# Two-layer decoder with attention, recurrence, rotary cross-attention and mixture of experts

A Trainium2 kernel in Tile, and a series of changes to it. Each change is traced through the code, then its result is given.

The kernel runs four batches of 256 tokens through a first layer and a recurrence, then through cross-attention over 1857 keys and a top-two mixture of eight experts. Cross-attention is cut into 32 `Pair` objects of two heads each: `score` fills tiles of keys by 512 query columns, `maximum` and `exponential` form the softmax numerators, `weigh` accumulates the values in PSUM, and `finish` normalises, projects and adds to `xs`. Generators that yield between pieces are placed at numbered points by `put`, and `steps` traces them between the steps of the pairs. TensorE does matmuls and transposes into banks from `p1` and `bank`, while VectorE, ScalarE and GpSimd do the elementwise work on SBUF tiles drawn from tagged pools. Tile orders the engines from the tiles that each instruction reads and writes, and each tag's fixed slot count limits how many of its tiles exist at once.

## The inputs

The reference program's inputs, by name, type and shape:

~~~text
x: float32 [4, 256, 256]
ctx_2048: float32 [4, 1601, 256]
pos_BxS2: int32 [4, 1601]
itok_BxS_4096_4607: int32 [4, 256]
mask_BxS2_bk0: bool [4, 1601]
L0_attn_qn_g: float32 [256]
L0_attn_qn_b: float32 [256]
L0_attn_kvn_g: float32 [256]
L0_attn_kvn_b: float32 [256]
L0_attn_Wq: float32 [256, 256]
L0_attn_bq: float32 [256]
L0_attn_Wkv: float32 [256, 512]
L0_attn_bkv: float32 [512]
L0_attn_Wo: float32 [256, 256]
L0_attn_bo: float32 [256]
L0_attn_ln_g: float32 [16]
L0_attn_ln_b: float32 [16]
L0_ffn_w_fc: float32 [1024, 256]
L0_ffn_w_proj: float32 [256, 1024]
L1_attn_norm_scale: float32 [256]
L1_attn_conv_w: float32 [256, 1, 4]
L1_attn_conv_b: float32 [256]
L1_attn_in_proj_w: float32 [768, 256]
L1_attn_dt_bias: float32 [256]
L1_attn_head_mix: float32 [16, 16]
L1_attn_out_proj_w: float32 [256, 256]
L1_xattn_Wq: float32 [2048, 256]
L1_xattn_Wk: float32 [512, 256]
L1_xattn_Wv: float32 [512, 256]
L1_xattn_Wo: float32 [256, 2048]
L1_xattn_q_norm_w: float32 [128]
L1_xattn_k_norm_w: float32 [128]
L1_ffn_w_gate: float32 [256, 8]
L1_ffn_wi_0: float32 [8, 256, 128]
L1_ffn_wi_1: float32 [8, 256, 128]
L1_ffn_wo: float32 [8, 128, 256]
~~~

## The kernel

This version passes the check below. Parts that the changes do not touch are left out, as marked.

~~~python
import math
from contextlib import ExitStack
import numpy as np
import concourse.bass as bass
import concourse.tile as tile
from concourse import mybir
from concourse._compat import with_exitstack
F32 = mybir.dt.float32
I32 = mybir.dt.int32
ENGINES = (mybir.EngineType.PE, mybir.EngineType.DVE, mybir.EngineType.Activation, mybir.EngineType.Pool)
U8 = mybir.dt.uint8
BF16 = mybir.dt.bfloat16
AF = mybir.ActivationFunctionType
ALU = mybir.AluOpType
AX = mybir.AxisListType
PSUM = bass.MemoryType.PSUM
P = 128
B, S, D = 4, 256, 256
S2 = 1601
S2P = 1664
NC2 = 13
NKEY = S + S2
NCH = 15
NS = 12
H0, HD0 = 16, 16
NKV, REP, HD1 = 4, 4, 128
FF = 1024
NA = 3
NDB = 3
NROPE = 3
TERN = 20
SIDE = 24
SIDEN = 4
RATE = 1
START = (0, 3, 9, 15)
NE, ME = 8, 128
NEG = -1.0e30
SCALE1 = float(np.float32(1.0) / np.sqrt(HD1).astype(np.float32))
QCLIP = 128.0 - 1e-6
PI_LO = 3.1415925
ROUND = 12582912.0
TWO_PI = (6.28125, 1.9340515e-3, 1.2556275e-6)
def _constants():
    f = np.float32
    p = np.arange(P)
    c = {}
    c["ident"] = np.eye(P, dtype=f)
    c["tri"] = np.where(p[None, :] <= p[:, None], 0.0, NEG).astype(f)
    c["par"] = (p[:, None] // HD0 % 2 == np.arange(2)[None, :]).astype(f)
    def interleaved(ang):
        cos, sin = np.cos(ang.astype(np.float64)), np.sin(ang.astype(np.float64))
        return np.repeat(cos, 2, 1), np.stack([-sin, sin], -1).reshape(len(ang), -1)
    def halves(ang):
        cos, sin = np.cos(ang.astype(np.float64)), np.sin(ang.astype(np.float64))
        return np.concatenate([cos, cos], 1), np.concatenate([-sin, sin], 1)
    t = np.arange(S, dtype=f)[:, None]
    freq0 = (np.arange(0, HD0, 2, dtype=f) / f(HD0)) * np.log(f(30000.0))
    freq1 = f(1.0) / f(10000.0) ** (np.arange(0, 16, 2, dtype=f) / f(16))
    for n, (cc, ss) in (("r0", interleaved(t * freq0[None])), ("r1", halves(t * freq1[None]))):
# ... lines 60 to 89 left out
_COLS = ("qg", "qb", "kg", "kb", "ns", "cb", "w0", "w1", "w2", "w3")
_ROWS = {"bqkv": (0, 768), "bo": (768, 256), "dtb": (1024, 256), "qnw": (1280, 128), "knw": (1408, 128)}
NROW = 1536
@with_exitstack
def decoder_kernel(ctx: ExitStack, tc: tile.TileContext, at, t, out):
    nc = tc.nc
    V, A, G, T = nc.vector, nc.scalar, nc.gpsimd, nc.tensor
    const = ctx.enter_context(tc.tile_pool(name="const", bufs=1))
    small = ctx.enter_context(tc.tile_pool(name="small", bufs=2))
    wk = ctx.enter_context(tc.tile_pool(name="wk", bufs=1))
    fr = ctx.enter_context(tc.tile_pool(name="fr", bufs=1))
    psa = ctx.enter_context(tc.tile_pool(name="psa", bufs=1, space=PSUM))
    twos = ExitStack()
    pst = [twos.enter_context(tc.tile_pool(name="pst", bufs=1, space=PSUM))]
# ... lines 104 to 106 left out
    def uid():
        count[0] += 1
        return count[0]
    def p1(name):
        ring[0] += 1
        if psb and ring[0] % 3 == 0:
            return psb[0].tile([P, 512], F32, tag="one", name=name, bufs=2)
        return psa.tile([P, 512], F32, tag="one", name=name, bufs=4)
    def p2(name):
        if pst:
            w = pst[0].tile([P, 1024], F32, tag="two", name=name, bufs=2)
            return w, [w[:, 0:512], w[:, 512:1024]]
        return None, [p1(name + "l"), p1(name + "h")]
    def bank(tag, name):
        return psb[0].tile([P, 512], F32, tag=tag, name=name) if psb else p1(name)
    def second_part():
        twos.close()
        pst.clear()
        psb.append(ctx.enter_context(tc.tile_pool(name="psb", bufs=1, space=PSUM)))
    def fa(b, name, dt=F32):
        return fr.tile([P, 512], dt, tag=f"a{b}", name=name, bufs=NA)
    def fb(b, name):
        return fr.tile([P, 1024], F32, tag=f"b{b}", name=name, bufs=4)
    def db(name):
        return wk.tile([P, 1024], F32, tag="db", name=name, bufs=NDB)
    def sm(shape, tag, name, bufs=2, dt=F32):
        return small.tile(shape, dt, tag=tag, name=name, bufs=bufs)
    xs = [const.tile([P, 2, D], F32, tag=f"x{b}", name=f"x{b}") for b in range(B)]
    def load_x(b):
        nc.sync.dma_start(out=xs[b], in_=t["x"][b].rearrange("(j p) d -> p j d", p=P))
    n_const = t["consts"].shape[1]
    cst = const.tile([P, n_const], F32, tag="cst", name="cst")
    soon = at["ones"][0]
    def load_consts(lo, hi):
        nc.scalar.dma_start(out=cst[:, lo:hi], in_=t["consts"][:, lo:hi])
    load_x(0)
    load_consts(0, soon)
    def cc(name):
        o, n = at[name]
        return cst[:, o : o + n]
    ident = cc("ident")
    cols = const.tile([P, 22], F32, tag="cols", name="cols")
    nc.scalar.dma_start(out=cols, in_=t["cols"])
    def col(name, c):
        k = 2 * _COLS.index(name) + c
        return cols[:, k : k + 1]
    lng, lnb = cols[:, 20:21], cols[:, 21:22]
    qln = const.tile([P, 2, 2], F32, tag="qln", name="qln")
    nhalf = const.tile([P, 4], F32, tag="nhalf", name="nhalf")
    V.memset(nhalf, -0.5)
    hpi = const.tile([P, 1], F32, tag="hpi", name="hpi")
    V.memset(hpi, math.pi / 2)
    def row(r, name):
        o, n = _ROWS[name]
        nc.scalar.dma_start(out=r[:, 0:n], in_=t["rows"][:, o : o + n].to_broadcast([P, n]))
        return r[:, 0:n]
    def weight(w, name, k0, k1, n0, n1, eng=None):
        c, n = (k1 - k0) // P, n1 - n0
        w = w[:, 0 : c * n].rearrange("p (c n) -> p c n", c=c)
        (eng or nc.sync).dma_start(out=w, in_=t[name][k0:k1, n0:n1].rearrange("(c p) n -> p c n", p=P))
        return w
    def moments(xb, nm):
        mv = sm([P, 2, 2], "mv", f"mv_{nm}")
        for j in range(2):
            st = sm([P, 6], "bnst", f"st_{nm}{j}")
            V.bn_stats(st, xb[:, j, :])
            V.bn_aggr(mv[:, j, :], st)
        return mv
    def rsqrt(v, eps, nm, n=2):
        e = sm([P, n], f"rse{n}", f"rse_{nm}")
        V.tensor_scalar(e, v, eps, 1e-30, ALU.add, ALU.max)
        r = sm([P, n], f"rsr{n}", f"rsr_{nm}")
        G.tensor_tensor(r, e, nhalf[:, :n], ALU.pow)
        return r
    def newton(v, nm, n):
        r = sm([P, n], f"nr{n}", f"nr_{nm}")
        ri = r.bitcast(I32)
        V.tensor_scalar(ri, v.bitcast(I32), 1, None, ALU.logical_shift_right)
        V.tensor_scalar(ri, ri, -1.0, float(0x5F3759DF), ALU.mult, ALU.add)
        q = sm([P, n], f"nq{n}", f"nq_{nm}")
        for _ in range(3):
            V.tensor_mul(q, r, r)
            V.scalar_tensor_tensor(q, v, -0.5, q, ALU.mult, ALU.mult)
            V.scalar_tensor_tensor(r, q, 1.5, r, ALU.add, ALU.mult)
        return r
    def twice_normed(mv, eps2, nm):
        arg = sm([P, 4], "arg", f"arg_{nm}")
        V.tensor_scalar(arg[:, 0:2], mv[:, :, 1], 1.0 + eps2, 1e-5 * eps2, ALU.mult, ALU.add)
        V.tensor_scalar(arg[:, 2:4], mv[:, :, 1], 1e-5, None, ALU.add)
        return rsqrt(arg, 0.0, nm, n=4)
    def centred(xh, xb, mv, r):
        xh = xh.rearrange("p (j d) -> p j d", j=2)
        nm = sm([P, 2], "nmr", f"nmr{uid()}", 4)
        V.scalar_tensor_tensor(nm, mv[:, :, 0], -1.0, r[:, 0:2], ALU.mult, ALU.mult)
        for j in range(2):
            A.activation(xh[:, j, :], xb[:, j, :], AF.Identity, bias=nm[:, j : j + 1], scale=r[:, j : j + 1])
        return xh
    def to_features(xh, nm):
        tp = p1(f"tp_{nm}")
        for c in range(2):
            for j in range(2):
                T.transpose(tp[:, c * 256 + j * P : c * 256 + (j + 1) * P], xh[:, j, c * P : (c + 1) * P], ident)
        return tp
    def w512(tag, name):
        return fr.tile([P, 512], F32, tag=tag, name=name, bufs=2 if tag == "ropu" else NROPE)
    def fw(name, k, n, eng, tag):
        n0 = (k // P) * n
        w = w512(tag, name) if n0 == 512 else fr.tile([P, n0], F32, tag=tag, name=name)
        return weight(w, name, 0, k, 0, n, eng)
    wqkv = fw("wqkv", D, 768, nc.sync, "w1")
    rows = fr.tile([P, 1280], F32, tag="w2", name="rows")
# ... lines 218 to 224 left out
    qnw, knw = (row(const.tile([P, HD1], F32, tag=n, name=n), n) for n in ("qnw", "knw"))
    identb = fr.tile([P, P], BF16, tag="identb", name="identb")
    G.tensor_copy(identb, ident)
    trib = fr.tile([P, 3, P], BF16, tag="trib", name="trib")
# ... lines 229 to 233 left out
    def shared_weights():
        for w in (first_weights["wfc"], first_weights["wpj"]):
# ... lines 236 to 241 left out
            gw = fr.tile([P, 1], F32, tag=nm, name=nm)
# ... lines 243 to 255 left out
        hmr = fr.tile([P, 2, 16], F32, tag="hmr", name="hmr")
# ... lines 257 to 538 left out
    def quantised(xn, nm):
        g = sm([P, 1], "qg", f"qg{nm}")
        V.tensor_reduce(g, xn, AX.X, ALU.max, apply_absolute_value=True)
        V.tensor_scalar(g, g, QCLIP / 128.0, None, ALU.mult)
        ng = sm([P, 1], "qng", f"qng{nm}")
        V.tensor_scalar(ng, g, -1.0, None, ALU.mult)
        V.tensor_scalar(xn, xn, g, ng, ALU.min, ALU.max)
# ... lines 546 to 604 left out
    def recurrence(b):
# ... lines 606 to 738 left out
        yield
        pw = p1(f"spw{b}")
        for j in range(2):
            for o in range(2):
                T.matmul(
                    pw[:, j * 256 : j * 256 + 256], lhsT=gate[:, o * 256 + j * P : o * 256 + (j + 1) * P], rhs=wout[:, o, :],
                    start=o == 0, stop=o == 1,
                )
        V.scalar_tensor_tensor(xf, pw, 0.5, xf, ALU.mult, ALU.add)
        yield
    def ea(name):
        return fa(2, name)
    def experts(b):
        xb = xs[b]
        wgt = sm([P, 2, NE], "wgt", f"wgt{b}", 1)
        nc.sync.dma_start(out=wgt, in_=t["wgt"].rearrange("(c p) n -> p c n", p=P))
        s8 = [P, 2, NE]
        iota = cc("iota8")[:, None, :].to_broadcast(s8)
        mv = moments(xb, f"mo{b}")
        yield
        r1 = rsqrt(mv[:, :, 1], 1e-5, f"mo{b}")
        yield
        xh = centred(ea(f"mxh{b}"), xb, mv, r1)
        yield
        tp = to_features(xh, f"mo{b}")
        yT = ea(f"yTm{b}")
        A.copy(yT, tp)
        yT = yT.rearrange("p (c t) -> p c t", c=2)
        yield
        pl = p1(f"pl{b}")
        for j in range(2):
            for c in range(2):
                T.matmul(pl[:, j * 8 : j * 8 + 8], lhsT=yT[:, c, j * P : (j + 1) * P], rhs=wgt[:, c, :], start=c == 0, stop=c == 1)
        lg = sm(s8, "lg", f"mlg{b}", 1)
        V.tensor_copy(lg.rearrange("p j e -> p (j e)"), pl[:, 0:16])
        yield
        tops, hots = [], []
        for k in range(2):
            m = sm([P, 2], f"m{k}", f"mm{b}{k}", 1)
            V.tensor_reduce(m, lg, AX.X, ALU.max)
            oh = sm(s8, f"oh{k}", f"oh{b}{k}", 1)
            V.tensor_tensor(oh, lg, m[:, :, None].to_broadcast(s8), ALU.is_equal)
            V.tensor_mul(oh, oh, iota)
            ix = sm([P, 2], "ix", f"ix{b}{k}", 1)
            V.tensor_reduce(ix, oh, AX.X, ALU.min)
            V.tensor_tensor(oh, iota, ix[:, :, None].to_broadcast(s8), ALU.is_equal)
            if k == 0:
                V.scalar_tensor_tensor(lg, oh, NEG, lg, ALU.mult, ALU.add)
            tops.append(m)
            hots.append(oh)
        w2 = sm([P, 2], "w2", f"w2{b}", 1)
        V.tensor_sub(w2, tops[1], tops[0])
        A.activation(w2, w2, AF.Exp)
        yield
        w1 = sm([P, 2], "w1", f"w1{b}", 1)
        V.tensor_scalar(w1, w2, 1.0, None, ALU.add)
        V.reciprocal(w1, w1)
        V.tensor_scalar(w1, w1, 0.5, None, ALU.mult)
        V.tensor_mul(w2, w2, w1)
        gts = sm(s8, "gts", f"gts{b}", 1)
        V.tensor_mul(gts, hots[0], w1[:, :, None].to_broadcast(s8))
        V.tensor_mul(hots[1], hots[1], w2[:, :, None].to_broadcast(s8))
        V.tensor_add(gts, gts, hots[1])
        yield
        for e2 in range(0, NE, 2):
            wi = db(f"wi{b}{e2}").rearrange("p (i c n) -> p i c n", i=2, c=2)
            for i, name in enumerate(("wi0", "wi1")):
                nc.sync.dma_start(
                    out=wi[:, i], in_=t[name][:, e2 * ME : (e2 + 2) * ME].rearrange("(c p) n -> p c n", p=P)
                )
            we = weight(fa(3, f"we{b}{e2}"), "woe", e2 * ME, (e2 + 2) * ME, 0, D)
            for f in range(2):
                e = e2 + f
                ph = p1(f"mph{b}{e}")
                for i in range(2):
                    for c in range(2):
                        T.matmul(
                            ph[:, i * 256 : i * 256 + 256], lhsT=wi[:, i, c, f * ME : (f + 1) * ME], rhs=yT[:, c, :],
                            start=c == 0, stop=c == 1,
                        )
                it = ea(f"it{b}{e}")[:, 0:256]
                A.activation(it, ph[:, 0:256], AF.Tanh, scale=0.5)
                V.scalar_tensor_tensor(it, it, 1.0, ph[:, 0:256], ALU.add, ALU.mult)
                V.tensor_mul(it, it, ph[:, 256:512])
                yield
                pe = p1(f"mpe{b}{e}")
                for j in range(2):
                    T.matmul(pe[:, j * 256 : j * 256 + 256], lhsT=it[:, j * P : (j + 1) * P], rhs=we[:, f, :], start=True, stop=True)
                for j in range(2):
                    V.scalar_tensor_tensor(
                        xb[:, j, :], pe[:, j * 256 : j * 256 + 256], gts[:, j, e : e + 1], xb[:, j, :], ALU.mult, ALU.add
                    )
                yield
        nc.sync.dma_start(out=out[b].rearrange("(j p) d -> p j d", p=P), in_=xb)
        yield
    def before(b):
        for stage in (self_attention, memory_attention, feed_forward, recurrence):
            yield from stage(b)
            if stage is self_attention:
                yield "attended"
    scored = [0]
    def s_tile(name):
        scored[0] += 1
        return fb(1 + (scored[0] - 1) % NS // 4, name).rearrange("p (i n) -> p i n", i=2)
    def run(gen):
        for _ in gen:
            pass
    bt = {}
    gt = {}
    NPAIR = 8
    LAST = NKEY - 14 * P
    def angles(b):
        d = bt.setdefault(b, {})
        pi = wk.tile([P, NCH], I32, tag="pi", name=f"pi{b}")
        nc.sync.dma_start(out=pi, in_=t["pos"][b])
        if b == 0:
            V.tensor_scalar(knw, knw, math.sqrt(HD1), None, ALU.mult)
        pf = wk.tile([P, NCH], F32, tag="pf", name=f"pf{b}")
        V.tensor_copy(pf, pi)
        sh = [P, NCH, 64]
        ang, sn = (
            fr.tile([P, 960], F32, tag=n, name=f"{n}{b}")[:, 0 : NCH * 64].rearrange(
                "p (a b) -> p a b", a=NCH
            )
            for n in ("ang", "sn")
        )
        V.tensor_mul(ang, pf[:, :, None].to_broadcast(sh), cc("invf")[:, None, :].to_broadcast(sh))
        yield
        V.tensor_scalar(sn, ang, 1.0 / (2 * math.pi), ROUND, ALU.mult, ALU.add)
        yield
        V.tensor_scalar(sn, sn, ROUND, None, ALU.subtract)
        yield
        for c in TWO_PI:
            V.scalar_tensor_tensor(ang, sn, -c, ang, ALU.mult, ALU.add)
            yield
        V.tensor_scalar(ang, ang, PI_LO, -PI_LO, ALU.min, ALU.max)
        yield
        A.activation(sn, ang, AF.Sin)
        A.activation(ang, ang, AF.Abs)
        A.activation(ang, ang, AF.Sin, bias=hpi, scale=-1.0)
        d["angles"] = (ang, sn)
        yield
    def tables(b, only="kq"):
        d = bt[b]
        ang, sn = d["angles"]
        for nm, n, w in (("k", NCH, knw), ("q", 2, qnw)):
            if nm not in only:
                continue
            tb = [P, n, 64]
            ctab = wk.tile([P, n, HD1], F32, tag=f"c{nm}", name=f"ctab{nm}{b}")
            stab = wk.tile([P, n, HD1], F32, tag=f"s{nm}", name=f"stab{nm}{b}")
            wlo, whi = w[:, None, 0:64].to_broadcast(tb), w[:, None, 64:128].to_broadcast(tb)
            d[nm] = (ctab, stab)
            V.tensor_mul(ctab[:, :, 0:64], ang[:, 0:n, :], wlo)
            V.tensor_mul(ctab[:, :, 64:128], ang[:, 0:n, :], whi)
            yield
            V.scalar_tensor_tensor(stab[:, :, 64:128], sn[:, 0:n, :], -1.0, whi, ALU.mult, ALU.mult)
            V.tensor_mul(stab[:, :, 0:64], sn[:, 0:n, :], wlo)
            yield
    def normed_tokens(b):
        mv = moments(xs[b], f"xb{b}")
        r1 = rsqrt(mv[:, :, 1], 1e-5, f"xb{b}")
        bt[b]["centred"] = lambda: centred(fa(0, f"bxh{b}"), xs[b], mv, r1)
    def token_features(b):
        tp = to_features(bt[b]["xh"], f"xb{b}")
        yT = fa(0, f"yTb{b}")
        A.copy(yT, tp)
        bt[b]["yT"] = yT.rearrange("p (c t) -> p c t", c=2)
    squares = fr.tile([P, 4, HD1 + 1], F32, tag="sqr", name="squares")
    V.memset(squares[:, :, HD1 : HD1 + 1], HD1 * 1e-6)
    def rope_tiles(nm):
        return squares, *(w512(t, f"{t}{nm}").rearrange("p (h d) -> p h d", h=4) for t in ("rope", "ropu"))
    def rotate(src, ctab, stab, sq, r, u):
        A.activation(sq[:, :, 0:HD1], src, AF.Square)
        V.tensor_mul(r, src, ctab)
        V.tensor_mul(u, src, stab)
    def factor(sq, r, u, n, nm, rn):
        r4, u4 = (a[:, 0:n, :].rearrange("p n (h d) -> p n h d", h=2) for a in (r, u))
        G.tensor_tensor(r4, r4, u4[:, :, ::-1, :], ALU.add)
        ss = sm([P, 4], "ss4", f"ss{nm}", 4)
        V.tensor_reduce(ss[:, 0:n], sq[:, 0:n, :], AX.X, ALU.add)
        G.tensor_tensor(rn, ss[:, 0:n], nhalf[:, 0:n], ALU.pow)
    def normed(r, rn, n):
        for q in range(n):
            A.activation(r[:, q, :], r[:, q, :], AF.Copy, scale=rn[:, q : q + 1])
    def odd(tag, name):
        return fr.tile([P, 2 * FF], F32, tag=tag, name=name)
    def tiles(b, g):
        if (b, g) not in gt:
            gt[b, g] = {
                "kT": odd("w3", f"kTb{b}{g}") if g % 2 else wk.tile([P, NKEY], F32, tag="kT", name=f"kTb{b}{g}"),
                "v": (
                    odd("w4", f"vb{b}{g}")[:, 0 : NCH * HD1] if g % 2 else wk.tile([P, NCH * HD1], F32, tag="v", name=f"vb{b}{g}")
                ).rearrange("p (c d) -> p c d", c=NCH),
                "kn": sm([P, NCH], f"kn{g % 2}", f"kn{b}{g}", 1),
                "wkv": weight(
                    wk.tile([P, 512], F32, tag="wkv", name=f"wkv{b}{g}", bufs=2), "wkv1", 0, D, g * 256, (g + 1) * 256
# ... lines 936 to 938 left out
    def prep_q(b, g, j):
        d, e = bt[b], tiles(b, g)
        if j == 0:
            e["wq"] = weight(
                fb(0, f"wq{b}{g}"), "wq1", 0, D, g * 512, (g + 1) * 512
            )
# ... lines 945 to 947 left out
        for c in range(2):
            T.matmul(pq, lhsT=d["yT"][:, c, j * P : (j + 1) * P], rhs=e["wq"][:, c, :], start=c == 0, stop=c == 1)
        ctab, stab = (a[:, j : j + 1, :].to_broadcast([P, 4, HD1]) for a in d["q"])
        rn = sm([P, 4], "rn4", f"rn{nm}", 4)
        sq, r, u = rope_tiles(nm)
        rotate(pq.rearrange("p (h d) -> p h d", h=4), ctab, stab, sq, r, u)
        factor(sq, r, u, 4, nm, rn)
        yield
        normed(r, rn, 4)
        yield
        tp = p1(f"tp{nm}")
        for h in range(4):
            T.transpose(tp[:, h * P : (h + 1) * P], r[:, h, :], ident)
        A.copy(e["qT"][:, :, j * P : (j + 1) * P], tp.rearrange("p (h t) -> p h t", h=4))
    def load_wo(b, g):
        w = fr.tile([P, 1280 if g % 2 else 1536], F32, tag=f"w{1 + g % 2}", name=f"wo{b}{g}")
        gt[b, g]["wo"] = weight(w, "wo1", g * 512, (g + 1) * 512, 0, D)
    def prep_kv(b, g, i):
        d, e = bt[b], tiles(b, g)
        nm = f"k{b}{g}{i}"
        n = min(4, NCH - 4 * i)
        k0 = max(0, 4 * i - 2)
        w = (4 * i + n - 2 - k0) * P
        cT = db(f"cT{nm}")[:, 0 : 2 * w].rearrange("p (c n) -> p c n", c=2)
        nc.sync.dma_start(out=cT, in_=t["ctxT"][b][:, k0 * P : k0 * P + w].rearrange("(c p) n -> p c n", p=P))
        sq, r, u = rope_tiles(nm)
        for h in range(0, n, 2):
            m = min(2, n - h)
            pk = p1(f"p{nm}{h}").rearrange("p (c n) -> p c n", c=2)
            for q in range(m):
                k = 4 * i + h + q
                for c in range(2):
                    o = (k - 2 - k0) * P
                    src = d["yT"][:, c, k * P : (k + 1) * P] if k < 2 else cT[:, c, o : o + P]
                    T.matmul(pk[:, q, :], lhsT=src, rhs=e["wkv"][:, c, :], start=c == 0, stop=c == 1)
            ctab, stab = (a[:, 4 * i + h : 4 * i + h + m, :] for a in d["k"])
            rotate(pk[:, 0:m, 0:HD1], ctab, stab, *(a[:, h : h + m, :] for a in (sq, r, u)))
            A.copy(e["v"][:, 4 * i + h : 4 * i + h + m, :], pk[:, 0:m, HD1:256])
        factor(sq, r, u, n, nm, e["kn"][:, 4 * i : 4 * i + n])
        yield
        tp = p1(f"tp{nm}")
        for q in range(n):
            T.transpose(tp[:, q * P : (q + 1) * P], r[:, q, :], ident)
        w = min(512, NKEY - 512 * i)
        A.copy(e["kT"][:, 512 * i : 512 * i + w], tp[:, 0:w])
    def before_head(b, g):
        if g == 0:
# ... lines 995 to 998 left out
        for i in (1, 2, 3):
            gen = prep_kv(b, g, i)
            next(gen)
            yield
            if late:
                run(late)
                yield
            late = gen
        run(late)
        yield "context"
        late = None
# ... lines 1010 to 1014 left out
        for gen in (prep_q(b, g, 0), prep_q(b, g, 1), prep_kv(b, g, 0)):
            next(gen)
            yield
            if late:
                run(late)
                yield
            late = gen
        run(late)
    class Pair:
        def __init__(self, b, g, h):
            self.b, self.g, self.h, self.nm = b, g, h, f"{b}{g}{h}"
            self.s = []
            self.rows = [P] * (NPAIR - 1) + [LAST]
            self.wide = [2] * (NPAIR - 1) + [1]
        def score(self, c):
            e = gt[self.b, self.g]
            q = e["qT"][:, self.h : self.h + 2, :].rearrange("p h t -> p (h t)")
            n, w = self.rows[c], self.wide[c]
            s = s_tile(f"s{self.nm}{c}")
            self.s.append(s)
            if c == 0:
                self.acc = fa(0, f"acc{self.nm}")
            for i in range(w):
                k = 2 * c + i
                pc = p1(f"bsc{self.nm}{k}")
                T.matmul(pc[0:n, :], lhsT=e["kT"][:, k * P : k * P + n], rhs=q, start=True, stop=True)
                A.activation(s[0:n, i, :], pc[0:n, :], AF.Copy, scale=e["kn"][0:n, k : k + 1])
                if k == 0:
                    V.tensor_scalar(self.acc, pc, e["kn"][:, 0:1], None, ALU.mult)
                else:
                    V.scalar_tensor_tensor(self.acc[0:n, :], pc[0:n, :], e["kn"][0:n, k : k + 1], self.acc[0:n, :], ALU.mult, ALU.max)
        def maximum(self):
            nm, acc = self.nm, self.acc
            tm = p1(f"tm{nm}")
            for i in range(4):
                T.transpose(tm[:, i * P : (i + 1) * P], acc[:, i * P : (i + 1) * P], ident)
            mq = sm([P, 4], "mq", f"mq{nm}")
            V.tensor_reduce(mq, tm.rearrange("p (i k) -> p i k", i=4), AX.X, ALU.max)
            yield
            self.bc = bank("bc", f"bc{nm}")
            for i in range(4):
                T.transpose(self.bc[:, i * P : (i + 1) * P], mq[:, i : i + 1].to_broadcast([P, P]), ident)
        def exponential(self, c):
            n, w, s = self.rows[c], self.wide[c], self.s[c]
            V.tensor_tensor(
                s[0:n, 0:w, :], s[0:n, 0:w, :], self.bc[0:n, None, :].to_broadcast([n, w, 512]), ALU.subtract
            )
            A.activation(s[0:n, 0:w, :], s[0:n, 0:w, :], AF.Exp)
            if c == 0:
                self.sum = fr.tile([P, 512], F32, tag="sum", name=f"sum{self.nm}", bufs=2)
                G.tensor_tensor(self.sum, s[:, 0, :], s[:, 1, :], ALU.add)
            else:
                for i in range(w):
                    G.tensor_tensor(self.sum[0:n, :], self.sum[0:n, :], s[0:n, i, :], ALU.add)
        def weigh(self, c):
            e = gt[self.b, self.g]
            if c == 0:
                self.po = bank("po", f"bpo{self.nm}")
            n = self.rows[c]
            for i in range(self.wide[c]):
                k = 2 * c + i
                T.matmul(self.po, lhsT=e["v"][0:n, k, :], rhs=self.s[c][0:n, i, :], start=k == 0, stop=k == NCH - 1)
        def finish(self):
            b, g, nm = self.b, self.g, self.nm
            e, su = gt[b, g], self.sum
            aT = fa(1, f"aT{nm}")
            e[self.h] = aT
            A.copy(aT, self.po)
            yield
            ts = p1(f"ts{nm}")
            for i in range(4):
                T.transpose(ts[:, i * P : (i + 1) * P], su[:, i * P : (i + 1) * P], ident)
            rs = sm([P, 4], "rs", f"rs{nm}")
            V.tensor_reduce(rs, ts.rearrange("p (i k) -> p i k", i=4), AX.X, ALU.add)
            V.reciprocal(rs, rs)
            yield
            rb = p1(f"rb{nm}")
            for i in range(4):
                T.transpose(rb[:, i * P : (i + 1) * P], rs[:, i : i + 1].to_broadcast([P, P]), ident)
            V.tensor_mul(aT, aT, rb)
            yield
            if self.h == 2:
                pw = p1(f"bpw{b}{g}")
                for j in range(2):
                    for h in range(4):
                        o = (h % 2) * 256 + j * P
                        T.matmul(
                            pw[:, j * 256 : j * 256 + 256], lhsT=e[h - h % 2][:, o : o + P], rhs=e["wo"][:, h, :],
                            start=h == 0, stop=h == 3,
                        )
                xf = xs[b].rearrange("p j d -> p (j d)")
                V.tensor_add(xf, xf, pw)
    heads = [(b, g) for b in range(B) for g in range(NKV)]
    pairs = [Pair(b, g, h) for b, g in heads for h in (0, 2)]
    QA, KA, HB, HC = (2, 6), (11, 13, 15, 17), 5, 8
    DE, DW = 10, 11
    places, taken = {}, set()
    STEPS = NPAIR * len(pairs) + DW + 5
    def put(place, gen, last=False, bank=False):
        while bank and place in taken:
            place += 1
        if bank:
            taken.add(place)
        places.setdefault(place, []).append((gen, last))
        return place
    def loader(b, g):
        load_wo(b, g)
        yield
    def tokens(b):
        normed_tokens(b)
        yield
        bt[b]["xh"] = bt[b]["centred"]()
        yield
        token_features(b)
        yield
    for n, pair in enumerate(pairs):
        e = NPAIR * n + NPAIR - 1
        gen = pair.maximum()
        put(2 * e + 2, gen, bank=True)
        put(2 * e + 5, gen, True)
        e += DW
        gen = pair.finish()
        put(2 * e + 1, gen)
        put(2 * e + 4, gen, bank=True)
        put(2 * e + 7, gen, pair.h == 0, bank=True)
        if pair.h:
            put(2 * e + 10, gen, True, bank=True)
    for k, (b, g) in enumerate(heads):
        base = 32 * (k - 1)
        if k:
            if g == 0:
                gen = angles(b)
                for i in range(9):
                    put(base - 81 + 6 * i, gen, i == 8)
                gen = tokens(b)
                for i, o in enumerate((-8, -6, -3)):
                    put(base + o, gen, i == 2, i == 2)
                for o, n in ((-5, "q"), (-3, "q"), (7, "k"), (11, "k")):
                    gen = tables(b, n) if o in (-5, 7) else gen
                    put(base + o, gen, o in (-3, 11))
            for f, when in ((prep_q, QA), (prep_kv, KA)):
                for i, o in enumerate(when):
                    gen = f(b, g, i)
                    spot = put(base + 2 * o, gen, bank=f is prep_q)
                    if f is prep_q:
                        put(spot + HB, gen)
                    put(spot + HC, gen, True, True)
        gen = loader(b, g)
        put(base + 60, gen, True)
    for b in range(B - 1):
        gen = experts(b)
        spot = 2 * (64 * (b + 1) + 17)
        for i in range(23):
            spot = put(spot, gen, i == 22, i not in (0, 1, 2, 5, 6)) + (5 if i > 6 else 3)
    def others(place):
        for gen, last in places.pop(place, ()):
            if last:
                run(gen)
            else:
                next(gen)
    def steps():
        for s in range(STEPS):
            n, c = divmod(s, NPAIR)
            m, i = divmod(s - DE, NPAIR)
            if 0 <= m < len(pairs):
                pairs[m].exponential(i)
            if n < len(pairs):
                pairs[n].score(c)
            others(2 * s)
            m, i = divmod(s - DW, NPAIR)
            if 0 <= m < len(pairs):
                pairs[m].weigh(i)
            others(2 * s + 1)
            yield s
    def behind(gen, end=None):
        ins = nc.cur_bb.bb.instructions
        n = len(ins)
        said = next(gen, end)
        latest = {}
        for i in ins[:n]:
            latest[i.engine] = i
        for i in ins[n:]:
            if i.engine in ENGINES and i.engine in latest:
                tc.add_manual_dep(
# ... lines 1199 to 1208 left out
    while not all(through):
        for b, gen in enumerate(gens):
            if tick >= START[b] and not through[b]:
                stage = (behind if b and tick < START[b] + 2 else next)(gen, "through")
                through[b] = stage == "through"
                if stage == "attended" and b == B - 1:
                    win = fw("win", D, 768, nc.sync, "w1")
                    wout = fw("wout", D, D, nc.sync, "rope")
                    second_part()
        if tick == 4:
            first_weights["wfc"] = fw("wfc", D, FF, nc.sync, "w3")
            first_weights["wpj"] = fw("wpj", FF, D, nc.sync, "w4")
        if tick >= TERN:
            behind(tern)
        if through[0] and psb:
            if said != "first":
                said = next(first, "first")
            else:
                for _ in range(RATE):
                    if step < 8 and through[1 + step // 4]:
                        step = next(work) + 1
        elif tick >= SIDE and tick % SIDEN == 0 and said != "context":
            said = behind(first)
        tick += 1
    run(first)
    run(work)
    assert not places, sorted(places)
    run(experts(B - 1))
def kernel(**inputs):
    import concourse.bacc as _bacc
    from concourse.bass_utils import run_bass_kernel_spmd as _run
    i = {k: np.asarray(v) for k, v in inputs.items()}
    consts, at = _constants()
    ctx = i["ctx_2048"]
    ctx_t = np.zeros((B, D, S2P), ctx.dtype)
    ctx_t[:, :, :S2] = ctx.transpose(0, 2, 1)
    pos = np.zeros((B, NCH * P), i["pos_BxS2"].dtype)
    pos[:, :S] = i["itok_BxS_4096_4607"]
    pos[:, S : S + S2] = i["pos_BxS2"]
    def two(a):
        return a.reshape(2, P).T
    conv = i["L1_attn_conv_w"].reshape(D, 4)
    cols = [
        two(i["L0_attn_qn_g"]), two(i["L0_attn_qn_b"]), two(i["L0_attn_kvn_g"]), two(i["L0_attn_kvn_b"]),
        two(i["L1_attn_norm_scale"]), two(i["L1_attn_conv_b"]), *(two(conv[:, k]) for k in range(4)),
        np.tile(i["L0_attn_ln_g"], 8)[:, None], np.tile(i["L0_attn_ln_b"], 8)[:, None],
    ]
    rows = [
        i["L0_attn_bq"], i["L0_attn_bkv"], i["L0_attn_bo"], i["L1_attn_dt_bias"], i["L1_xattn_q_norm_w"], i["L1_xattn_k_norm_w"],
    ]
    kv = np.stack([i["L1_xattn_Wk"].reshape(NKV, HD1, D), i["L1_xattn_Wv"].reshape(NKV, HD1, D)], 1)
    hm = np.repeat(i["L1_attn_head_mix"], 16, 0).reshape(2, P, 16).transpose(1, 0, 2)
    arrays = {
        "x": i["x"],
        "ctx": ctx,
        "ctxT": ctx_t,
        "mask": i["mask_BxS2_bk0"],
        "pos": pos.reshape(B, NCH, P).transpose(0, 2, 1),
        "consts": consts,
        "cols": np.concatenate(cols, 1),
        "rows": np.concatenate(rows)[None, :],
        "wqkv": np.concatenate([i["L0_attn_Wq"], i["L0_attn_Wkv"]], 1),
        "wo0": i["L0_attn_Wo"],
        "wfc": i["L0_ffn_w_fc"].T,
        "wpj": i["L0_ffn_w_proj"].T,
        "win": i["L1_attn_in_proj_w"].T,
        "wout": i["L1_attn_out_proj_w"].T,
        "hmrep": hm,
        "wkv1": kv.reshape(2 * NKV * HD1, D).T,
        "wq1": i["L1_xattn_Wq"].T,
        "wo1": i["L1_xattn_Wo"].T,
        "wgt": i["L1_ffn_w_gate"],
        "wi0": i["L1_ffn_wi_0"].transpose(1, 0, 2).reshape(D, NE * ME),
        "wi1": i["L1_ffn_wi_1"].transpose(1, 0, 2).reshape(D, NE * ME),
        "woe": i["L1_ffn_wo"].reshape(NE * ME, D),
    }
    nc = _bacc.Bacc("TRN2", target_bir_lowering=False, num_devices=1)
    feed, aps = {}, {}
    for name, a in arrays.items():
        a = np.ascontiguousarray(a)
        feed[f"in_{name}"] = a
        aps[name] = nc.dram_tensor(f"in_{name}", a.shape, mybir.dt.from_np(a.dtype), kind="ExternalInput").ap()
    out = nc.dram_tensor("out", (B, S, D), F32, kind="ExternalOutput").ap()
    with tile.TileContext(nc) as tc:
        decoder_kernel(tc, at, aps, out)
    r = _run(nc, [feed], core_ids=[0])
    return r.results[0]["out"]
~~~

## The check

Each version is built for the chip and then run in the instruction-level simulator with its race detector on. The run must end, and the outputs must be finite and agree with the reference within bounds. A version can fail by a data race (a PSUM bank conflict among them), a semaphore race, a deadlock, NaN or inf, wrong values, a read of memory that it has not written, or a refusal by the build. The simulator fills memory that was never written with NaN and refuses most reads of bytes that still belong to an earlier tile. Tile gives a tile its slot at its first write; tiles of one tag take their slots in the order in which the code first writes them, while other ready work may be reordered; a deadlock over slots is found when the kernel is built.

## Change 1, to the kernel above

~~~diff
--- before.py
+++ after.py
@@ -30,6 +30,7 @@
 NROPE = 3
 TERN = 20
 SIDE = 24
+KEPT = 3
 SIDEN = 4
 RATE = 1
 START = (0, 3, 9, 15)
@@ -746,10 +747,11 @@
                 )
         V.scalar_tensor_tensor(xf, pw, 0.5, xf, ALU.mult, ALU.add)
         yield
-    def ea(name):
-        return fa(2, name)
     def experts(b):
         xb = xs[b]
+        final = b == B - 1
+        def ea(name, place=0):
+            return fa(place if final else 2, name)
         wgt = sm([P, 2, NE], "wgt", f"wgt{b}", 1)
         nc.sync.dma_start(out=wgt, in_=t["wgt"].rearrange("(c p) n -> p c n", p=P))
         s8 = [P, 2, NE]
@@ -795,7 +797,7 @@
         V.reciprocal(w1, w1)
         V.tensor_scalar(w1, w1, 0.5, None, ALU.mult)
         V.tensor_mul(w2, w2, w1)
-        gts = sm(s8, "gts", f"gts{b}", 1)
+        gts = sm(s8, f"gts{final}", f"gts{b}", 1)
         V.tensor_mul(gts, hots[0], w1[:, :, None].to_broadcast(s8))
         V.tensor_mul(hots[1], hots[1], w2[:, :, None].to_broadcast(s8))
         V.tensor_add(gts, gts, hots[1])
@@ -1026,6 +1028,8 @@
             self.s = []
             self.rows = [P] * (NPAIR - 1) + [LAST]
             self.wide = [2] * (NPAIR - 1) + [1]
+            self.final = (b, g, h) == (B - 1, NKV - 1, 2)
+            self.own = NPAIR - 3 if self.final else NPAIR
         def score(self, c):
             e = gt[self.b, self.g]
             q = e["qT"][:, self.h : self.h + 2, :].rearrange("p h t -> p (h t)")
@@ -1063,6 +1067,12 @@
             if c == 0:
                 self.sum = fr.tile([P, 512], F32, tag="sum", name=f"sum{self.nm}", bufs=2)
                 G.tensor_tensor(self.sum, s[:, 0, :], s[:, 1, :], ALU.add)
+            elif c == self.own:
+                self.rest = fa(0, f"rest{self.nm}")
+                V.tensor_add(self.rest, s[:, 0, :], s[:, 1, :])
+            elif c > self.own:
+                for i in range(w):
+                    V.tensor_add(self.rest[0:n, :], self.rest[0:n, :], s[0:n, i, :])
             else:
                 for i in range(w):
                     G.tensor_tensor(self.sum[0:n, :], self.sum[0:n, :], s[0:n, i, :], ALU.add)
@@ -1078,32 +1088,33 @@
             b, g, nm = self.b, self.g, self.nm
             e, su = gt[b, g], self.sum
             aT = fa(1, f"aT{nm}")
-            e[self.h] = aT
             A.copy(aT, self.po)
             yield
             ts = p1(f"ts{nm}")
+            parts = (su, self.rest) if self.final else (su,)
             for i in range(4):
-                T.transpose(ts[:, i * P : (i + 1) * P], su[:, i * P : (i + 1) * P], ident)
+                for a in parts:
+                    T.matmul(
+                        ts[:, i : i + 1], lhsT=a[:, i * P : (i + 1) * P], rhs=cc("ones")[:, 0:1],
+                        start=a is parts[0], stop=a is parts[-1],
+                    )
             rs = sm([P, 4], "rs", f"rs{nm}")
-            V.tensor_reduce(rs, ts.rearrange("p (i k) -> p i k", i=4), AX.X, ALU.add)
-            V.reciprocal(rs, rs)
-            yield
-            rb = p1(f"rb{nm}")
-            for i in range(4):
-                T.transpose(rb[:, i * P : (i + 1) * P], rs[:, i : i + 1].to_broadcast([P, P]), ident)
-            V.tensor_mul(aT, aT, rb)
-            yield
-            if self.h == 2:
-                pw = p1(f"bpw{b}{g}")
+            V.reciprocal(rs, ts[:, 0:4])
+            if not self.final:
+                yield
+            for h in range(2):
+                pw = p1(f"bpw{nm}{h}")
                 for j in range(2):
-                    for h in range(4):
-                        o = (h % 2) * 256 + j * P
-                        T.matmul(
-                            pw[:, j * 256 : j * 256 + 256], lhsT=e[h - h % 2][:, o : o + P], rhs=e["wo"][:, h, :],
-                            start=h == 0, stop=h == 3,
-                        )
-                xf = xs[b].rearrange("p j d -> p (j d)")
-                V.tensor_add(xf, xf, pw)
+                    o = h * 256 + j * P
+                    T.matmul(
+                        pw[:, j * 256 : j * 256 + 256], lhsT=aT[:, o : o + P], rhs=e["wo"][:, self.h + h, :], start=True, stop=True
+                    )
+                for j in range(2):
+                    V.scalar_tensor_tensor(
+                        xs[b][:, j, :], pw[:, j * 256 : j * 256 + 256], rs[:, 2 * h + j : 2 * h + j + 1], xs[b][:, j, :], ALU.mult, ALU.add
+                    )
+                if not self.final:
+                    yield
     heads = [(b, g) for b in range(B) for g in range(NKV)]
     pairs = [Pair(b, g, h) for b, g in heads for h in (0, 2)]
     QA, KA, HB, HC = (2, 6), (11, 13, 15, 17), 5, 8
@@ -1135,9 +1146,10 @@
         e += DW
         gen = pair.finish()
         put(2 * e + 1, gen)
-        put(2 * e + 4, gen, bank=True)
-        put(2 * e + 7, gen, pair.h == 0, bank=True)
-        if pair.h:
+        if not pair.final:
+            put(2 * e + 4, gen, bank=True)
+        put(2 * e + 7, gen, pair.final, bank=True)
+        if not pair.final:
             put(2 * e + 10, gen, True, bank=True)
     for k, (b, g) in enumerate(heads):
         base = 32 * (k - 1)
@@ -1164,8 +1176,10 @@
     for b in range(B - 1):
         gen = experts(b)
         spot = 2 * (64 * (b + 1) + 17)
-        for i in range(23):
+        pieces = 23 if b < B - 2 else 23 - 2 * KEPT
+        for i in range(pieces):
             spot = put(spot, gen, i == 22, i not in (0, 1, 2, 5, 6)) + (5 if i > 6 else 3)
+    kept = gen
     def others(place):
         for gen, last in places.pop(place, ()):
             if last:
@@ -1233,7 +1247,13 @@
     run(first)
     run(work)
     assert not places, sorted(places)
-    run(experts(B - 1))
+    gen = experts(B - 1)
+    for _ in range(KEPT):
+        next(gen)
+        next(kept)
+        next(kept)
+    run(kept)
+    run(gen)
 def kernel(**inputs):
     import concourse.bacc as _bacc
     from concourse.bass_utils import run_bass_kernel_spmd as _run
~~~

The softmax divisor now comes from matmuls with `ones` and scales each projected pair in `finish`, the final pair splits its sum with `rest`, and the end of `kept` interleaves with the last `experts`. Two things are to be checked: whether each column of `ts` and `rs` holds the full sum for its tokens, and whether `gen` and `kept` never need one slot while both tiles are live.

In `finish`, matmul i takes `lhsT=a[:, i * P : (i + 1) * P]` against a column of `ones`. It sums over the partitions, which are keys, so row m of column i is the sum for pair column 128i + m. For every pair but the final one, `exponential` puts all eight c into `sum`. The final pair, with `own` 5, puts c 0 to 4 there and 5 to 7 into `rest`, and its second matmul accumulates onto the first. The next column's `start` clears written bits, not data (the Trainium skill, PSUM page). `rs` column `2 * h + j` covers offset `h * 256 + j * P`, exactly the `lhsT` offset used for `pw`, so each column divides its own tokens.

`kept` is `experts(2)` with 17 of its 24 yields spent: seven before the loop and five experts. Three `next(gen)` reach the yield after `centred`; they take `wgt`, `mv`, `bnst`, the `rsqrt` and `nmr` tiles, and `mxh3` from `a0`. `kept` read its `wgt` before its fifth yield and now takes only `db`, `a2`, `a3` and banks. `run(kept)` ends before `gen` continues, so neither holds a slot that the other needs.

Verdict: it passes the check.

Result: the version passed the check.

## Change 2, on top of change 1

~~~diff
--- before.py
+++ after.py
@@ -802,36 +802,52 @@
         V.tensor_mul(hots[1], hots[1], w2[:, :, None].to_broadcast(s8))
         V.tensor_add(gts, gts, hots[1])
         yield
-        for e2 in range(0, NE, 2):
-            wi = db(f"wi{b}{e2}").rearrange("p (i c n) -> p i c n", i=2, c=2)
-            for i, name in enumerate(("wi0", "wi1")):
-                nc.sync.dma_start(
-                    out=wi[:, i], in_=t[name][:, e2 * ME : (e2 + 2) * ME].rearrange("(c p) n -> p c n", p=P)
+        weights = {}
+        def inner(e):
+            e2 = e - e % 2
+            if e == e2:
+                wi = db(f"wi{b}{e2}").rearrange("p (i c n) -> p i c n", i=2, c=2)
+                for i, name in enumerate(("wi0", "wi1")):
+                    nc.sync.dma_start(
+                        out=wi[:, i], in_=t[name][:, e2 * ME : (e2 + 2) * ME].rearrange("(c p) n -> p c n", p=P)
+                    )
+                weights[e2] = wi, weight(fa(3, f"we{b}{e2}"), "woe", e2 * ME, (e2 + 2) * ME, 0, D)
+            wi = weights[e2][0]
+            ph = p1(f"mph{b}{e}")
+            for i in range(2):
+                for c in range(2):
+                    T.matmul(
+                        ph[:, i * 256 : i * 256 + 256], lhsT=wi[:, i, c, e % 2 * ME : (e % 2 + 1) * ME], rhs=yT[:, c, :],
+                        start=c == 0, stop=c == 1,
+                    )
+            it = ea(f"it{b}{e}", 1)[:, 0:256]
+            A.activation(it, ph[:, 0:256], AF.Tanh, scale=0.5)
+            V.scalar_tensor_tensor(it, it, 1.0, ph[:, 0:256], ALU.add, ALU.mult)
+            V.tensor_mul(it, it, ph[:, 256:512])
+            return it
+        def outer(e, it):
+            pe = p1(f"mpe{b}{e}")
+            for j in range(2):
+                T.matmul(
+                    pe[:, j * 256 : j * 256 + 256], lhsT=it[:, j * P : (j + 1) * P], rhs=weights[e - e % 2][1][:, e % 2, :],
+                    start=True, stop=True,
                 )
-            we = weight(fa(3, f"we{b}{e2}"), "woe", e2 * ME, (e2 + 2) * ME, 0, D)
-            for f in range(2):
-                e = e2 + f
-                ph = p1(f"mph{b}{e}")
-                for i in range(2):
-                    for c in range(2):
-                        T.matmul(
-                            ph[:, i * 256 : i * 256 + 256], lhsT=wi[:, i, c, f * ME : (f + 1) * ME], rhs=yT[:, c, :],
-                            start=c == 0, stop=c == 1,
-                        )
-                it = ea(f"it{b}{e}")[:, 0:256]
-                A.activation(it, ph[:, 0:256], AF.Tanh, scale=0.5)
-                V.scalar_tensor_tensor(it, it, 1.0, ph[:, 0:256], ALU.add, ALU.mult)
-                V.tensor_mul(it, it, ph[:, 256:512])
-                yield
-                pe = p1(f"mpe{b}{e}")
-                for j in range(2):
-                    T.matmul(pe[:, j * 256 : j * 256 + 256], lhsT=it[:, j * P : (j + 1) * P], rhs=we[:, f, :], start=True, stop=True)
-                for j in range(2):
-                    V.scalar_tensor_tensor(
-                        xb[:, j, :], pe[:, j * 256 : j * 256 + 256], gts[:, j, e : e + 1], xb[:, j, :], ALU.mult, ALU.add
-                    )
-                yield
-        nc.sync.dma_start(out=out[b].rearrange("(j p) d -> p j d", p=P), in_=xb)
+            for j in range(2):
+                V.scalar_tensor_tensor(
+                    xb[:, j, :], pe[:, j * 256 : j * 256 + 256], gts[:, j, e : e + 1], xb[:, j, :], ALU.mult, ALU.add
+                )
+        ahead = 2 if final else 0
+        its = []
+        for e in range(NE + ahead):
+            if e < NE:
+                its.append(inner(e))
+                if not final:
+                    yield
+            if e >= ahead:
+                outer(e - ahead, its[e - ahead])
+            yield
+        for j in range(2):
+            (nc.scalar if final and j else nc.sync).dma_start(out=out[b, j * P : (j + 1) * P], in_=xb[:, j, :])
         yield
     def before(b):
         for stage in (self_attention, memory_attention, feed_forward, recurrence):
~~~

The expert loop is split into `inner` and `outer`, the last batch runs `inner` two experts ahead, and the output is stored in two halves. Two things are to be checked: whether the slots of `it`, `wi` and `we` suffice for every tile live across the two-expert lead, and whether the other batches keep the yield count that the placed pieces and `kept` rely on.

With `ahead` 2 the last batch traces `inner` 0, 1, 2, then `outer` 0, `inner` 3, `outer` 1, and so on. `it` comes from `a1`, which has `NA` = 3 slots. After `inner(2)` three are live, and `inner(3)` needs the slot of expert 0, whose last readers, the `mpe` matmuls of `outer(0)`, are traced before it. `wi` is read only in `inner(e2)` and `inner(e2 + 1)`, so one of the three `db` slots is live. `we` is last read in `outer(e2 + 1)`, traced after `inner(e2 + 3)` and before `inner(e2 + 4)`, so two of the three `a3` slots are live. Every first write waits only on readers traced earlier.

For the other batches `ahead` is 0, and each expert yields after `inner` and after `outer`: 16 yields. Seven before the loop and one after the stores make 24. Batches 0 and 1 take 22 `next` and a `run`. Batch 2 takes 17 `next`, six through `next(kept)`, then `run(kept)`, so no `next` meets an exhausted generator. Each store sends `xb[:, j, :]` to rows `j * P : (j + 1) * P`, which together cover all 256 rows.

Verdict: it passes the check.

Result: the version passed the check.

## Change 3, on top of change 1

~~~diff
--- before.py
+++ after.py
@@ -853,8 +853,6 @@
         d = bt.setdefault(b, {})
         pi = wk.tile([P, NCH], I32, tag="pi", name=f"pi{b}")
         nc.sync.dma_start(out=pi, in_=t["pos"][b])
-        if b == 0:
-            V.tensor_scalar(knw, knw, math.sqrt(HD1), None, ALU.mult)
         pf = wk.tile([P, NCH], F32, tag="pf", name=f"pf{b}")
         V.tensor_copy(pf, pi)
         sh = [P, NCH, 64]
~~~

The multiplication of `knw` by `math.sqrt(HD1)` at the first batch's `angles` is removed. Two things are to be checked: whether `knw` in the key tables and the factor `kn` computed by `factor` together give the keys the scale that the scores need, and whether the load of `knw` by `row` is still ordered before its first read in `tables`.

`squares` holds 129 columns per head, the last set to `HD1 * 1e-6`. `factor` therefore sums Σk² + 128·1e-6, and its `ALU.pow` with -0.5 gives 1/(√128·rms). Queries and keys share this code. For a query the extra 1/√128 is the score scale of a 128-wide head. For a key the same 1/√128 sits in `kn`, and in the version it starts from the deleted line put √128 into `knw`, which `tables` multiplies into `ctab` and `stab`. Nothing now cancels it, so `score`, which scales by `kn`, produces every score 11.3 times too small.

The load of `knw` is a DMA issued by `row` into a `const` tile, and `tables` reads that tile through `wlo` and `whi`. Tile orders this read behind the DMA, so the data is present and finite.

`exponential` subtracts the maximum before `AF.Exp`, which leaves the score differences shrunk by 11.3. The weights come out far too flat. The one multiplication at `b == 0` served the key tables of every batch, so `finish` adds a wrong attention result to `xs` for all four, and the outputs are wrong values.

Verdict: it gives wrong values.

Result: the version gave wrong values.

~~~text
output 0 (4, 256, 256): relative error 3.863e-02 (under 2e-2 is asked for); farthest at (2, 151, 68): 0.008798003196716309 for -1.6481436491012573
~~~

## Change 4, to the kernel above

~~~diff
--- before.py
+++ after.py
@@ -746,10 +746,11 @@
                 )
         V.scalar_tensor_tensor(xf, pw, 0.5, xf, ALU.mult, ALU.add)
         yield
-    def ea(name):
-        return fa(2, name)
     def experts(b):
         xb = xs[b]
+        final = b == B - 1
+        def ea(name, place=0):
+            return fa(place if final else 2, name)
         wgt = sm([P, 2, NE], "wgt", f"wgt{b}", 1)
         nc.sync.dma_start(out=wgt, in_=t["wgt"].rearrange("(c p) n -> p c n", p=P))
         s8 = [P, 2, NE]
~~~

The helper `ea` moves into `experts`, where the last batch takes its work tiles from tag `a0` and the other batches keep `a2`. Two things are to be checked: whether the three `a0` slots are released by the attention tiles and suffice for `xh`, `yT` and `it`, and whether every call of `ea` lies inside `experts` after its definition.

`NA` is 3, so `a0` has three slots of 512 floats, and `xh`, `yT` and `it` use 512, 512 and 256. The last batch's `experts` is traced by `run(experts(B - 1))`, after `run(work)`. By then the transposes of every `acc` in `maximum`, those of `bxh`, and the projections that read `yTb` all stand earlier in the code, and none of them needs a tile of this generator. Inside it, `mxh3` is last read by the transposes in `to_features`, and `yTm3` stays until the last `mph` matmul. Each `it` is last read by its `mpe` matmuls, traced before the next `it` is first written. One slot stays with `yT` and two rotate, so each first write waits only on earlier readers.

The three calls in `experts` are `centred(ea(f"mxh{b}"), xb, mv, r1)`, `yT = ea(f"yTm{b}")` and `it = ea(f"it{b}{e}")[:, 0:256]`. All follow the two definitions at the top of the body. Each generator binds its own `final` and `ea`, and each call leaves `place` at 0. Batches 0 to 2 therefore still draw from `a2`, in unchanged order.

Verdict: it passes the check.

Result: the version passed the check.
